# A change to a kernel

A Trainium2 kernel in raw Bass. Each change is traced through the code before it is run; then its result is given, and at the end why.

## The inputs

From the reference program:

~~~python
kernel_name = 'mk_metaformer_d4_conv_nhwc768_r4_90e6b5'
~~~

The reference program's inputs, by name, type and shape:

~~~text
x: float32 [1, 16, 16, 192]
L0_conv_wq: float32 [12, 16, 192]
L0_conv_bq: float32 [12, 16]
L0_conv_wk: float32 [12, 16, 192]
L0_conv_bk: float32 [12, 16]
L0_conv_wv: float32 [12, 16, 192]
L0_conv_bv: float32 [12, 16]
L0_conv_rel_pos_h: float32 [31, 16]
L0_conv_rel_pos_w: float32 [31, 16]
L0_conv_proj_w: float32 [192, 192]
L0_conv_proj_b: float32 [192]
L0_ffn_Wg: float32 [192, 8]
L0_ffn_W1: float32 [8, 192, 768]
L0_ffn_b1: float32 [8, 768]
L0_ffn_W2: float32 [8, 768, 192]
L0_ffn_b2: float32 [8, 192]
L1_conv_qkv_w: float32 [192, 576]
L1_conv_qkv_b: float32 [576]
L1_conv_proj_w: float32 [192, 192]
L1_conv_proj_b: float32 [192]
L1_conv_rel_pos_h: float32 [63, 16]
L1_conv_rel_pos_w: float32 [63, 16]
L1_ffn_Wr: float32 [192, 8]
L1_ffn_br: float32 [8]
L1_ffn_Wfc: float32 [8, 192, 768]
L1_ffn_bfc: float32 [8, 768]
L1_ffn_Wproj: float32 [8, 768, 192]
L1_ffn_bproj: float32 [8, 192]
L2_conv_qkv_w: float32 [192, 576]
L2_conv_qkv_b: float32 [576]
L2_conv_proj_w: float32 [192, 192]
L2_conv_proj_b: float32 [192]
L2_conv_rel_pos_h: float32 [63, 16]
L2_conv_rel_pos_w: float32 [63, 16]
L2_ffn_ln1_w: float32 [192]
L2_ffn_ln2_w: float32 [192]
L2_ffn_c_attn_w: float32 [576, 192]
L2_ffn_c_proj_w: float32 [192, 192]
L2_ffn_w_g: float32 [8, 192]
L2_ffn_c_fc: float32 [8, 192, 768]
L2_ffn_c_proj_e: float32 [8, 768, 192]
L3_conv_gate_w: float32 [8, 192]
L3_conv_w1: float32 [8, 768, 192]
L3_conv_b1: float32 [8, 768]
L3_conv_w2: float32 [8, 192, 768]
L3_conv_b2: float32 [8, 192]
L3_conv_ws1: float32 [768, 192]
L3_conv_bs1: float32 [768]
L3_conv_ws2: float32 [192, 768]
L3_conv_bs2: float32 [192]
L3_ffn_Wg_s: float32 [1, 192, 384]
L3_ffn_Wu_s: float32 [1, 192, 384]
L3_ffn_Wd_s: float32 [1, 384, 192]
L3_ffn_Wg_r: float32 [8, 192, 384]
L3_ffn_Wu_r: float32 [8, 192, 384]
L3_ffn_Wd_r: float32 [8, 384, 192]
L3_ffn_W_router: float32 [192, 8]
L3_ffn_expert_bias: float32 [8]
~~~

## The kernel

This version passes the check below. Parts that the changes do not touch are left out, as marked.

~~~python
from contextlib import ExitStack
import concourse.bass as bass
from concourse import mybir
F32 = mybir.dt.float32
F32R = mybir.dt.float32r
U32 = mybir.dt.uint32
ALU = mybir.AluOpType
ACT = mybir.ActivationFunctionType
AX = mybir.AxisListType
P = 128
SIDE = 16
T = SIDE * SIDE
TT = T // P
C = 192
KC = 2
CH = C // KC
CR = C - P
NH = 12
HD = C // NH
SLOT = 64
PAIRS = NH // 2
GROUPS = NH // 4
REL = 2 * SIDE - 1
RELS = 2 * REL
RELW = RELS * NH
RELH = RELW // KC
E = 8
HB = 3
SB = 2
SC = 2 * SB
CAP = 64
NEG = -3.0e38
CONST = {}
# ... lines 34 to 38 left out
CONST_W = _at
ATTN = (dict(rel=True, eps=1e-6), dict(rel=True, eps=1e-6), dict(rel=True, eps=1e-6), dict(rel=False, eps=1e-5))
MOE = (
# ... lines 42 to 47 left out
BASE = [sum(m["n"] for m in MOE[:i] if not m["cap"]) for i in range(len(MOE) + 1)]
EP = E // 2
SHIFT = (0, 0, 0, 0, 1)
USED = ((0, 0), (4, 4), (8, 8), (9, 9), (14, 13))
FUNC = {"relu": ACT.Relu, "gelu_tanh": ACT.Gelu_apprx_tanh, "gelu": ACT.Gelu, "glu": ACT.Silu}
BLOCKS = (("attn", 0), ("moe", 0), ("attn", 1), ("moe", 1), ("attn", 2), ("attn", 3), ("moe", 2), ("moe", 3), ("moe", 4))
LN_WEIGHT = {("attn", 3): 0, ("moe", 2): 1}
def metaformer_kernel(nc, a, out):
    ctx = ExitStack()
    with ctx:
        def sb(name, shape, dt=F32):
            return ctx.enter_context(nc.sbuf_tensor(name, shape, dt))
        def sem(name):
            return ctx.enter_context(nc.semaphore(name))
# ... lines 62 to 86 left out
        relall = att_rel[:, 0:TT * RELW].rearrange("p (t r n) -> p t r n", t=TT, r=RELS)
        rel = att_rel[:, TT * RELW:TT * RELW + TT * 2 * SIDE * NH].rearrange("p (t a r n) -> p t a r n", t=TT, a=2, r=SIDE)
        q_st = sb("q_st", [P, TT, NH, SLOT], F32R)
        k_st = sb("k_st", [P, TT, NH, SLOT], F32R)
# ... lines 91 to 140 left out
        scratch = nc.dram_tensor("rel_scratch", [3, T, RELW], F32, kind="Internal").ap()
        bank = [ctx.enter_context(nc.psum_tensor(f"bank{i}", [P, 512], F32)) for i in range(8)]
        B_QT0, B_QK, B_REL, B_V = (0, 2), (1, 2), (3, 4, 5, 6), 7
        B_KT, B_QT = (0, 1, 2), (3, 4, 5)
        B_S, B_PT, B_O, B_PROJ = ((6, 7), (0, 1)), (2, 3), (4, 5, 4), (6, 7)
        B_H, B_Y, B_R, B_B2 = (0, 1, 2), (3, 4), 5, 6
        B_LN, B_WARM = (7, 6), 0
        B_XD, B_HP, B_HT, B_YP, B_SUM = (0, 1), ((0, 1), (2, 3)), (5, 6), 7, 4
# ... lines 149 to 160 left out
        f_ready = sem("qk_full_ready")
        qr_psum, qr_dve, qr_act = sem("rel_rows_psum"), sem("rel_rows_dve"), sem("rel_rows_act")
        var_ready, rstd_ready, xn_ready = sem("var_ready"), sem("rstd_ready"), sem("xn_ready")
        xT_psum, xT_act, xT_dve = sem("xT_psum"), sem("xT_act"), sem("xT_dve")
# ... lines 165 to 194 left out
        def w1_cols(w, b):
            w = w[:, :] if len(w.shape) == 2 else w[:, :, :].rearrange("p k n -> p (k n)")
            return w.rearrange("p (k n) -> p k n", k=KC)[:, :, b * 2 * P:(b + 1) * 2 * P]
        def ln_bank(t, rows):
            return bank[B_LN[t]][0:rows, 0:KC * P].rearrange("p (k n) -> p k n", k=KC)
        def keys_of(n, t):
            return (t + 1) * P if n == 3 else T
        def scores_bank(n, p, t):
            return bank[B_S[p % 2][t]][:, :].rearrange("p (h k) -> p h k", h=2)[:, :, 0:keys_of(n, t)]
        def looped(m):
            return (MOE[m]["n"] - 1) // 2
        def split_count(m):
            return m + 1 if m < 2 else m
        def rel_ap(i, t, along):
            step_h, step_w = SIDE * RELW, RELW
            if along == 0:
                first_at, step_h = t * (SIDE // TT) * NH, step_h + NH
            else:
                first_at, step_w = REL * NH, step_w + NH
            return bass.AP(scratch.tensor, i * T * RELW + t * P * RELW + first_at,
                           [[step_h, SIDE // TT], [step_w, SIDE], [1, SIDE * NH]])
        def sides(n):
            return 1 if n == 0 else 2
        def kw_bank(i, row):
            return bank[B_REL[i]][row:row + SIDE, 0:3 * P].rearrange("p (a k) -> p a k", a=3)
        def kw_rows(i, head, row):
            return kT[row:row + SIDE, 3 * (i // 2):3 * (i // 2) + 3, head, (i % 2) * P:(i % 2 + 1) * P]
        def rel_row(head):
            return SLOT * (1 - head)
        def high_low(tile, t):
            return tile[:, t].rearrange("p n (g s) -> p n g s", s=HD)
        def rel_slots(t, part, first):
            return q_st[:, t].rearrange("p (a h) s -> p a h s", h=2)[:, :, ::-1, part * 32 + first * SIDE:part * 32 + 2 * SIDE]
        def rel_values(t, first):
            return rel[:, t, first:2].rearrange("p a r n -> p (a r) n").rearrange("p s (a h) -> p a h s", h=2)
        block = ctx.enter_context(nc.Block())
        @block.sync
        def _(sp):
            def load_expert(m, j, i):
                e = 2 * j + i
                s = e if m == 2 else (i + SHIFT[m]) % 2
                first = isinstance(j, int) and j == 0
                last = 2 * j + BASE[m] + i - 1
                two_slots = s < 2 and not (first and m in (0, 3))
                if s in (4, 5):
                    sp.wait_ge(qk_psum, 3 * TT)
                elif s in (6, 7):
                    sp.wait_ge(s_psum, len(ATTN) * PAIRS * TT)
                    sp.wait_ge(proj_psum, len(ATTN) * TT)
                elif m == 3 and first:
                    sp.wait_ge(yp_psum, 1)
                elif two_slots:
# ... lines 247 to 254 left out
            def load_attn(i):
                if i:
                    sp.dma_start(wqkv[:, i], a[f"A{i}_wqkv"]).then_inc(aw_in[i], 16)
                if ATTN[i]["rel"]:
                    sp.dma_start(bq_col[:, i], a[f"A{i}_bq"]).then_inc(aw_in[i], 16)
                    sp.dma_start(reltab[:, i], a[f"A{i}_reltab"]).then_inc(aw_in[i], 16)
                    sp.dma_start(bqkv[:, i], a[f"A{i}_bqkv"].partition_broadcast(P)).then_inc(aw_in[i], 16)
                    sp.dma_start(bproj[:, i], a[f"A{i}_bproj"].partition_broadcast(P)).then_inc(aw_in[i], 16)
                sp.dma_start(wproj[:, i], a[f"A{i}_wproj"]).then_inc(aw_in[i], 16)
            def load_small(m):
                sp.dma_start(wr[0:a[f"M{m}_wr"].shape[0], m], a[f"M{m}_wr"]).then_inc(mw_in[m], 16)
                if MOE[m]["rbias"]:
                    for t in range(TT):
                        sp.dma_start(rbias[:, m // 4, t], a[f"M{m}_rbias"].partition_broadcast(P)).then_inc(mw_in[m], 16)
                if MOE[m]["b"]:
                    n = MOE[m]["n"]
                    k = (0, 1, None, 2)[m]
                    sp.dma_start(b1[:, k, 0:n * 2 * HB], a[f"M{m}_b1"]).then_inc(mw_in[m], 16)
                    sp.dma_start(b2[0:n, k], a[f"M{m}_b2"]).then_inc(mw_in[m], 16)
# ... lines 274 to 279 left out
            for kind, n in BLOCKS:
                if kind == "attn":
                    if ATTN[n]["rel"]:
                        for t in range(TT):
                            sp.wait_ge(rel_dve, TT * n + t + 1)
# ... lines 285 to 288 left out
                        for t in range(TT):
                            sp.wait_ge(rel_out[t], 16 * (n + 1))
                            for along in range(sides(n)):
                                sp.dma_start(rel[:, t, 1 - along].rearrange("p r n -> p (r n)"), rel_ap(n, t, along))\
                                    .then_inc(rel_in[t], 16)
                    if n < 2:
# ... lines 295 to 322 left out
        def _(pool):
            def ln(n):
                pool.wait_ge(var_ready, n + 1)
                pool.tensor_tensor(rstd[:, :], var_eps[:, :], minus_half[:, :], ALU.pow).then_inc(rstd_ready, 1)
# ... lines 327 to 356 left out
            def split(m, j, i):
                s = (i + SHIFT[m]) % 2
                g = 2 * j + BASE[m] + i
                very_first = isinstance(g, int) and g == 0
                pool.wait_ge(w2_in[s], 16 * (j + USED[m][s] + 1))
                for b in range(SB):
# ... lines 363 to 407 left out
        def _(act):
            def x_transposed(k, weight):
                kind, n = BLOCKS[k]
                split_too = kind == "moe" and not MOE[n]["cap"]
                rows = P if split_too else CH
                for t in range(TT if split_too else 0):
# ... lines 414 to 424 left out
            def attn(n):
                if ATTN[n]["rel"]:
                    for t in range(TT):
                        act.wait_ge(rel_psum, 4 * n + 2 * t + 2)
# ... lines 429 to 454 left out
                for b in range(3):
                    act.wait_ge(qT_psum, 3 * n + b + 1)
                    act.activation(qT[0:SLOT, 2 * b:2 * b + 2, 0, :],
                                   bank[B_QT[b]][0:SLOT, :].rearrange("p (a t) -> p a t", a=2), ACT.Copy).then_inc(qT_act, 1)
                if ATTN[n]["rel"]:
                    for t in range(TT):
                        act.wait_ge(rel_in[t], 16 * sum(sides(i) for i in range(n + 1)))
                        act.activation(rel_slots(t, 0, 2 - sides(n)), rel_values(t, 2 - sides(n)), ACT.Copy).then_inc(rel_hi_ready, 1)
                    for b in range(3):
                        act.wait_ge(qr_psum, 3 * n + b + 1)
                        act.activation(qT[0:SLOT, 2 * b:2 * b + 2, 1, :],
                                       bank[B_KT[b]][0:SLOT, :].rearrange("p (a t) -> p a t", a=2), ACT.Copy).then_inc(qr_act, 1)
                def exps(p):
                    for t in range(TT):
                        act.wait_ge(nmax_ready, 2 * (n * PAIRS + p) + t + 1)
                        for h in range(2):
                            act.activation(probs[:, p % 2, t, h, 0:keys_of(n, t)], scores_bank(n, p, t)[:, h], ACT.Exp,
                                           bias=nmax[:, p % 2, t, h:h + 1],
                                           accum_out=rsum[:, p % 2, t, h:h + 1]).then_inc(exp_ready, 1)
                def outputs(g):
                    act.wait_ge(o_psum, n * PAIRS + 2 * (g + 1))
                    act.activation(oT[:, g, :], bank[B_O[g]][:, 0:T], ACT.Copy).then_inc(o_ready, 1)
                exps(0)
                exps(1)
                for p in range(PAIRS):
                    act.wait_ge(pT_psum, n * PAIRS + p + 1)
                    act.activation(pT[:, p % 2, 0].rearrange("p h t -> p (h t)"), bank[B_PT[0]][:, :], ACT.Copy).then_inc(pT_act, 1)
                    if p + 2 < PAIRS:
                        exps(p + 2)
                    if p and p % 2 == 0:
                        outputs(p // 2 - 1)
                outputs(GROUPS - 1)
            def split(m, j, i, b):
                s = (i + SHIFT[m]) % 2
                if b == 0:
                    act.wait_ge(w1_in[s], 16 * (j + USED[m][s] + 1))
                act.activation(w1_cols(w1_hi, b), w1_cols(w1[s], b), ACT.Copy).then_inc(w1_hi_ready, 1)
            def places():
                act.wait_ge(xd_psum, 1)
                act.activation(xdT[:, 0], bank[B_XD[0]][0:CH, :], ACT.Copy, scale=lnw[:, 1, 0:1]).then_inc(xd_act, 1)
                def gelu(ep):
                    for b in range(2):
                        act.wait_ge(hp_psum, 2 * ep + b + 1)
                        if ep and b:
                            act.wait_ge(hpT_psum, 2 * ep)
                        act.activation(hplace[:, b * 384:(b + 1) * 384], bank[B_HP[ep % 2][b]][:, 0:384], ACT.Gelu)\
                            .then_inc(hp_ready, 1)
                gelu(0)
                act.wait_ge(combT_psum, 2)
                act.activation(combT[:, 2:4, :].rearrange("p a t -> p (a t)"), bank[B_HT[1]][:, :], ACT.Copy).then_inc(combT_act, 1)
                for ep in range(EP):
                    act.wait_ge(hpT_psum, 2 * ep + 1)
                    act.activation(hplaceT[:, 0:384], bank[B_HT[0]][:, 0:384], ACT.Copy).then_inc(hpT_act, 1)
                    if ep + 1 < EP:
                        gelu(ep + 1)
            def moe(m, k):
                cfg = MOE[m]
                def logit_exps():
                    act.wait_ge(negm_ready, m + 1)
                    for t in range(TT):
                        act.activation(expl[:, t, :], logits[:, t, :], ACT.Exp, bias=nmax_l[:, t:t + 1]).then_inc(expl_ready, 1)
                if cfg["b"]:
                    act.wait_ge(mw_in[m], {0: 48, 1: 80, 3: 48}[m])
                def expert(j, i, last=False):
                    g = BASE[m] + i
                    for b in range(HB):
                        act.wait_ge(h_psum, 3 * (2 * j + g) + b + 1)
                        if cfg["act"] == "glu":
                            act.activation(silu_g[:, b, :], bank[B_H[b]][:, 0:T], ACT.Silu).then_inc(silu_ready, 1)
                        elif not cfg["b"]:
                            act.activation(hid[:, 2 * b:2 * b + 2, :].rearrange("p c t -> p (c t)"), bank[B_H[b]][:, :],
                                           FUNC[cfg["act"]]).then_inc(h_ready, 1)
                        else:
                            kb = (0, 1, None, 2)[m]
                            for c in range(2):
                                at = (2 * j + i) * 2 * HB + 2 * b + c
                                ins = act.activation(hid[:, 2 * b + c, :], bank[B_H[b]][:, c * T:(c + 1) * T],
                                                     FUNC[cfg["act"]], bias=b1[:, kb, bass.ds(at, 1)])
                            ins.then_inc(h_ready, 1)
                        if not cfg["split2"] and not last:
                            split(m, j + i, 1 - i, b)
                    for b in range(HB if cfg["split2"] and not last else 0):
                        split(m, j + i, 1 - i, b)
                if cfg["cap"]:
                    logit_exps()
                    return places()
                expert(0, 0)
                logit_exps()
                expert(0, 1)
                if cfg["b"]:
                    kb = (0, 1, None, 2)[m]
                    act.wait_ge(gT_psum, kb + 1)
                    act.activation(gT[0:cfg["n"], :], bank[B_R][0:cfg["n"], T:2 * T], ACT.Copy).then_inc(gT_ready, 1)
                with act.Fori(1, looped(m)) as j:
                    for i in range(2):
                        expert(j, i)
                if cfg["n"] > E:
                    expert(E // 2, 0, last=True)
                else:
                    expert(E // 2 - 1, 0)
                    expert(E // 2 - 1, 1, last=True)
            def onehot_rows(src):
                for head in range(2):
                    row = rel_row(head)
                    act.activation(kT[row:row + SLOT, :, head, :], src[row:row + SLOT, :].unsqueeze(1).broadcast_to([SLOT, PAIRS, T]),
                                   ACT.Copy).then_inc(hotT_ready, 1)
            k = 0
            for kind, n in BLOCKS:
                if kind == "moe" and n != 2:
                    for b in range(HB):
                        split(n, 0, 0, b)
                if (kind, n) == ("attn", 1):
                    act.wait_ge(s_psum, PAIRS * TT)
                    act.wait_ge(hotT_ready, 3)
                    onehot_rows(hotT)
                x_transposed(k, LN_WEIGHT.get((kind, n)))
                if kind == "attn":
                    if n == 0:
                        act.wait_ge(hot_psum, 1)
                        onehot_rows(bank[B_QT0[0]][:, T:2 * T])
                        act.activation(hotT[:, :], bank[B_QT0[0]][:, T:2 * T], ACT.Copy).then_inc(hotT_ready, 1)
                    attn(n)
                else:
                    moe(n, k)
                k += 1
        @block.tensor
        def _(pe):
            def x_transposed(k, n):
                wide = P if BLOCKS[k][0] == "moe" and BLOCKS[k][1] != 2 else CH
                stay_warm(9 if BLOCKS[k] == ("attn", 3) else 5)
                if k == 0:
                    pe.wait_ge(ident_in, 16)
                for t in range(TT):
                    pe.wait_ge(xn_ready, 2 * n + t + 1)
                    for c in range(KC):
                        ins = pe.transpose(bank[B_LN[t]][0:wide, c * P:(c + 1) * P], xn[:, t, c * wide:(c + 1) * wide], ident)
                    ins.then_inc(xT_psum, 1)
                stay_warm(2 if BLOCKS[k][0] == "moe" else 1)
            def stay_warm(times, b=B_WARM):
                for _ in range(times):
                    pe.matmul(bank[b][:, 0:T], warm[:, 0:P], warm[:, :], start=True, stop=True)
            def attn(n, k):
                if n == 0:
                    pe.wait_ge(wqkv0_in, 16)
                else:
                    pe.wait_ge(aw_in[n], 96 if ATTN[n]["rel"] else 32)
                pe.wait_ge(xT_act, k + 1)
                pe.wait_ge(xT_dve, k + 1)
                if ATTN[n]["rel"]:
                    for h in range(KC):
                        for c in range(KC):
                            ins = pe.matmul(bank[B_QT0[h]][0:CH, 0:T], wqkv[:, n, c, h * CH:(h + 1) * CH],
                                            xT[0:CH, c, :], start=(c == 0), stop=(c == KC - 1))
                        ins.then_inc(qTs_psum, 1)
                def values(*tiles):
                    for t in tiles:
                        for c in range(KC):
                            ins = pe.matmul(bank[B_V][:, t * C:(t + 1) * C], xT[0:CH, c, t * P:(t + 1) * P],
                                            wqkv[:, n, c, 2 * C:3 * C], start=(c == 0), stop=(c == KC - 1))
                        ins.then_inc(v_psum, 1)
                if ATTN[n]["rel"]:
                    values(0)
                    if n == 0:
                        pe.wait_ge(aw_in[0], 80)
                    pe.wait_ge(qTs_ready, 2 * (n + 1))
                    for t in range(TT):
                        for h in range(KC):
                            cols = sides(n) * REL * NH // 2
                            pe.matmul(bank[B_REL[2 * t + h]][:, 0:cols], qTs[:, h, t * P:(t + 1) * P], reltab[:, n, 0:cols],
                                      start=True, stop=True).then_inc(rel_psum, 1)
                    if n == 0:
                        pe.wait_ge(hot_ready, 2 * TT)
                        for t in range(TT):
                            ins = pe.transpose(bank[B_QT0[0]][:, T + t * P:T + (t + 1) * P], hot_st[:, t, :], ident)
                        ins.then_inc(hot_psum, 1)
                    values(1)
                for t in range(TT):
                    for c in range(KC):
                        ins = pe.matmul(bank[B_QK[t]][:, 0:2 * C], xT[0:CH, c, t * P:(t + 1) * P], wqkv[:, n, c, 0:2 * C],
                                        start=(c == 0), stop=(c == KC - 1))
                    ins.then_inc(qk_psum, 1)
                if not ATTN[n]["rel"]:
                    values(0, 1)
                if n == 0:
                    pe.wait_ge(rel_dve, TT)
                    pe.wait_ge(rel_act, TT)
                    for i in range(4):
                        half, key_rows = i // 2, range(i % 2 * (SIDE // 2), (i % 2 + 1) * (SIDE // 2))
                        for kh in key_rows:
                            tokens = qTs[:, half, :].rearrange("p (h w) -> p w h", w=SIDE)[:, kh, :]
                            offsets = reltab[:, 0, (REL + SIDE - 1 - kh) * NH // 2:(REL + 2 * SIDE - 1 - kh) * NH // 2]\
                                .rearrange("p (r a h) -> p h r a", r=SIDE, h=2)
                            for head in range(2):
                                row = rel_row(head)
                                at = (kh - key_rows[0]) * SIDE
                                ins = pe.matmul(kw_bank(i, row)[:, :, at:at + SIDE].rearrange("p a k -> p k a"), tokens,
                                                offsets[:, head], start=True, stop=True)
                        ins.then_inc(kw_psum, 1)
                if n == 0:
                    pe.wait_ge(pool_ready, 2)
                    pe.wait_ge(hotT_ready, 3)
                pe.wait_ge(k_ready, TT * (n + 1))
                for b in range(3):
                    for p in range(2):
                        for t in range(TT):
                            h = 2 * (2 * b + p)
                            ins = pe.transpose(bank[B_KT[b]][:, p * T + t * P:p * T + (t + 1) * P],
                                               k_st[:, t, h:h + 2, :].rearrange("p h s -> p (h s)").bitcast(F32), ident)
                    ins.then_inc(kT_psum, 1)
                if n == 0:
                    pe.wait_ge(kw_act, 8)
                    pe.wait_ge(kw_dve, 8)
                pe.wait_ge(q_ready, TT * (n + 1))
                for b in range(3):
                    for p in range(2):
                        for t in range(TT):
                            h = 2 * (2 * b + p)
                            ins = pe.transpose(bank[B_QT[b]][:, p * T + t * P:p * T + (t + 1) * P],
                                               q_st[:, t, h:h + 2, :].rearrange("p h s -> p (h s)").bitcast(F32), ident)
                    ins.then_inc(qT_psum, 1)
                pe.wait_ge(v_ready, n + 1)
                stay_warm(3 if n < 3 else 0, B_V)
                if ATTN[n]["rel"]:
                    pe.wait_ge(kT_act, 3 * (n + 1))
                    pe.wait_ge(kT_dve, 3 * (n + 1))
                    if n == 0:
                        pe.wait_ge(rowhot_ready, 2 * TT)
                    for t in range(TT):
                        pe.wait_ge(q_rel_ready, TT * n + t + 1)
                        for b in range(3):
                            for p in range(2):
                                h = 2 * (2 * b + p)
                                ins = pe.transpose(bank[B_KT[b]][:, p * T + t * P:p * T + (t + 1) * P],
                                                   q_st[:, t, h:h + 2, :].rearrange("p h s -> p (h s)").bitcast(F32), ident)
                            if t == TT - 1:
                                ins.then_inc(qr_psum, 1)
                def scores(p):
                    b = p // 2
                    if p == 0:
                        pe.wait_ge(kT_act, 3 * (n + 1))
                        pe.wait_ge(kT_dve, 3 * (n + 1))
                        if n < 2:
                            pe.wait_ge(hotT_ready, 3 + 2 * n)
                    if p % 2 == 0:
                        pe.wait_ge(qT_act, 3 * n + b + 1)
                        pe.wait_ge(qT_dve, 3 * n + b + 1)
                    if p < 3 and ATTN[n]["rel"]:
                        ready = (1, 2, 3)[p]
                        pe.wait_ge(qr_act, 3 * n + ready)
                        pe.wait_ge(qr_dve, 3 * n + ready)
                    for t in range(TT):
                        for h in range(2):
                            ins = pe.matmul(scores_bank(n, p, t)[:, h], qT[:, p, h, t * P:(t + 1) * P], kT[:, p, h, 0:keys_of(n, t)],
                                            start=True, stop=True)
                        ins.then_inc(s_psum, 1)
                def project(g):
                    pe.wait_ge(o_ready, GROUPS * n + g + 1)
                    for t in range(TT):
                        ins = pe.matmul(bank[B_PROJ[t]][:, 0:C], oT[:, g, t * P:(t + 1) * P], wproj[:, n, g, :],
                                        start=(g == 0), stop=(g == GROUPS - 1))
                        if g == GROUPS - 1:
                            ins.then_inc(proj_psum, 1)
                scores(0)
                scores(1)
                def probs_transposed(p):
                    if p:
                        pe.wait_ge(pT_act, n * PAIRS + p)
                        pe.wait_ge(pT_dve, n * PAIRS + p)
                    for t in range(TT):
                        if p == 0 and t == 0:
                            pe.wait_ge(p_ready_dve, n + 1)
                        else:
                            pe.wait_ge(p_ready, (TT * PAIRS - 1) * n + TT * p + t)
                        for h in range(2):
                            for kt in range(keys_of(n, t) // P):
                                ins = pe.transpose(bank[B_PT[kt]][:, h * T + t * P:h * T + (t + 1) * P],
                                                   probs[:, p % 2, t, h, kt * P:(kt + 1) * P], ident)
                    ins.then_inc(pT_psum, 1)
                def values_summed(p):
                    pe.wait_ge(pT_act, n * PAIRS + p + 1)
                    pe.wait_ge(pT_dve, n * PAIRS + p + 1)
                    if p == 4:
                        pe.wait_ge(o_ready, GROUPS * n + 1)
                    for kt in range(TT):
                        for h in range(2):
                            row = 32 * ((2 * p + h) % 4)
                            first_q = kt * P if n == 3 else 0
                            ins = pe.matmul(bank[B_O[p // 2]][row:row + 32, first_q:T], v_st[:, kt, 2 * p + h, :],
                                            pT[:, p % 2, kt, h, first_q:T], start=(kt == 0), stop=(kt == TT - 1),
                                            skip_group_check=(n == 3))
                    ins.then_inc(o_psum, 1)
                pe.wait_ge(qT_act, 3 * (n + 1))
                pe.wait_ge(qT_dve, 3 * (n + 1))
                if ATTN[n]["rel"]:
                    pe.wait_ge(qr_act, 3 * (n + 1))
                    pe.wait_ge(qr_dve, 3 * (n + 1))
                stay_warm(2 if n == 3 else 1, B_PT[0])
                for p in range(PAIRS):
                    if p == 0:
                        probs_transposed(0)
                        scores(2)
                        continue
                    if p + 2 < PAIRS:
                        pe.wait_ge(p_ready, (TT * PAIRS - 1) * n + TT * p + 1)
                        scores(p + 2)
                    probs_transposed(p)
                    values_summed(p - 1)
                    if p + 2 >= PAIRS:
                        project(p + 2 - PAIRS)
                values_summed(PAIRS - 1)
                project(GROUPS - 1)
            def places():
                stay_warm(5)
                pe.wait_ge(sel_ready, 1)
                earlier, ones = consts[:, CONST["earlier"]], consts[:, CONST["ones"]]
                pe.matmul(bank[B_R][:, 64:64 + E], earlier, sel[:, 0, :], start=True, stop=True)
                pe.matmul(bank[B_R][:, 64 + E:64 + 2 * E], ones, sel[:, 0, :], start=True, stop=False)
                pe.matmul(bank[B_R][:, 64 + E:64 + 2 * E], earlier, sel[:, 1, :], start=False, stop=True)\
                    .then_inc(pos_psum, 1)
                stay_warm(2)
                for t in range(TT):
                    pe.wait_ge(disp_ready, t + 1)
                    for c in range(KC):
                        ins = pe.matmul(bank[B_XD[c]][0:CH, :], xn[:, t, c * CH:(c + 1) * CH], disp[:, t],
                                        start=(t == 0), stop=(t == TT - 1))
                ins.then_inc(xd_psum, 1)
                def up(ep):
                    for ab in range(2):
                        s = 2 * ep + ab
                        times = (USED[2][s] if s < 2 else 0) + 1
                        pe.wait_ge(w1_in[s], 16 * times)
                        pe.wait_ge(w2_in[s], 16 * times)
                    for b in range(2):
                        for c in range(KC):
                            for ab in range(2):
                                e = 2 * ep + ab
                                ins = pe.matmul(bank[B_HP[ep % 2][b]][ab * CAP:(ab + 1) * CAP, 0:384],
                                                xdT[:, c, e * CAP:(e + 1) * CAP],
                                                w1[e][0:CH, c * 768 + b * 384:c * 768 + (b + 1) * 384],
                                                start=(c == 0), stop=(c == KC - 1))
                        ins.then_inc(hp_psum, 1)
                def add(ep):
                    pe.wait_ge(yp_ready, ep + 1)
                    if ep == 0:
                        pe.wait_ge(combT_act, 1)
                        pe.wait_ge(combT_dve, 1)
                    for t in range(TT):
                        ins = pe.matmul(bank[B_SUM][:, t * C:(t + 1) * C], combT[:, ep, t * P:(t + 1) * P], yplace[:, :],
                                        start=(ep == 0 and t == 0), stop=(ep == EP - 1), skip_group_check=True)
                    if ep == EP - 1:
                        ins.then_inc(sum_psum, 1)
                pe.wait_ge(xd_act, 1)
                pe.wait_ge(xd_dve, 1)
                up(0)
                for t in range(TT):
                    pe.wait_ge(comb_ready, t + 1)
                for b in range(2):
                    for p in range(2):
                        for t in range(TT):
                            ep = 2 * b + p
                            ins = pe.transpose(bank[B_HT[b]][:, p * T + t * P:p * T + (t + 1) * P],
                                               comb[:, t, ep * P:(ep + 1) * P], ident)
                    ins.then_inc(combT_psum, 1)
                for ep in range(EP):
                    if ep + 1 < EP:
                        up(ep + 1)
                    for b in range(2):
                        pe.wait_ge(hp_ready, 2 * ep + b + 1)
                        if ep == 0 and b == 0:
                            pe.wait_ge(combT_dve, 1)
                        if ep == 0 and b == 1:
                            pe.wait_ge(combT_act, 1)
                        for c in range(HB):
                            ins = pe.transpose(bank[B_HT[b]][:, c * P:(c + 1) * P],
                                               hplace[:, (b * HB + c) * P:(b * HB + c + 1) * P], ident)
                        ins.then_inc(hpT_psum, 1)
                    if ep:
                        add(ep - 1)
                    for c in range(2 * HB):
                        if c == 0:
                            pe.wait_ge(hpT_act, ep + 1)
                        if c == HB:
                            pe.wait_ge(hpT_dve, ep + 1)
                        for ab in range(2):
                            ins = pe.matmul(bank[B_YP][ab * CAP:(ab + 1) * CAP, 0:C],
                                            hplaceT[:, c * P + ab * CAP:c * P + (ab + 1) * CAP],
                                            w2[2 * ep + ab][:, c * C:(c + 1) * C],
                                            start=(c == 0), stop=(c == 2 * HB - 1))
                    ins.then_inc(yp_psum, 1)
                add(EP - 1)
            def moe(m, k):
                cfg = MOE[m]
                pe.wait_ge(mw_in[m], {0: 48, 1: 80, 2: 32, 3: 48, 4: 48}[m])
                def router():
                    pe.wait_ge(xT_act, k + 1)
                    pe.wait_ge(xT_dve, k + 1)
                    for t in range(TT):
                        for c in range(KC):
                            rows = CH if cfg["cap"] else (P, CR)[c]
                            ins = pe.matmul(bank[B_R][:, t * E:(t + 1) * E], xT[0:rows, c, t * P:(t + 1) * P],
                                            wr[0:rows, m, c, :], start=(c == 0), stop=(c == KC - 1))
                    ins.then_inc(r_psum, 1)
                def expert(j, i):
                    g = BASE[m] + i
                    s = (i + SHIFT[m]) % 2
                    glu = cfg["act"] == "glu"
                    very_first = isinstance(j, int) and j == 0 and i == 0
                    if very_first:
                        pe.wait_ge(xT_lo_ready, TT * split_count(m))
                    for b in range(HB):
                        if very_first and b == 1:
                            router()
                        pe.wait_ge(w1_lo_ready, 3 * (2 * j + g) + b + 1)
                        for c2 in range(2):
                            at = (2 * b + c2) * P
                            for q, (w, xs) in enumerate(((w1_hi[:, 0, at:at + P], xT_hi[:, 0, :]),
                                                         (w1_hi[:, 0, at:at + P], xT_lo[:, :]),
                                                         (w1_hi[:, 1, at:at + P], xT_hi[:, 1, :]),
                                                         (w1_lo[:, 0, at:at + P], xT_hi[:, 0, :]),
                                                         (w1_lo[:, 1, at:at + P], xT_hi[:, 1, :]))):
                                ins = pe.matmul(bank[B_H[b]][:, c2 * T:(c2 + 1) * T], w, xs, start=(q == 0), stop=(q == 4))
                        ins.then_inc(h_psum, 1)
                    pe.wait_ge(w2_in[s], 16 * (j + USED[m][s] + 1))
                    pe.wait_ge(acc_done, 2 * (2 * j + g))
                    nc2 = HB if glu else 2 * HB
                    plain = nc2 - (SC if cfg["split2"] else 0)
                    for c in range(plain):
                        if glu:
                            pe.wait_ge(glu_ready, 3 * (2 * j + g - BASE[4]) + c + 1)
                        elif c % 2 == 0:
                            pe.wait_ge(h_ready, 3 * (2 * j + g) + c // 2 + 1)
                        for t in range(TT):
                            ins = pe.matmul(bank[B_Y[t]][:, 0:C], hid[:, c, t * P:(t + 1) * P], w2[s][:, c * C:(c + 1) * C],
                                            start=(c == 0), stop=(c == nc2 - 1), skip_group_check=cfg["split2"])
                            if c == nc2 - 1:
                                ins.then_inc(y_psum, 1)
                    for c in range(nc2 - plain):
                        if c % 2 == 0:
                            pe.wait_ge(hid_lo_ready, SB * (2 * j + g) + c // 2 + 1)
                            pe.wait_ge(w2_lo_ready, SB * (2 * j + g) + c // 2 + 1)
                        for t in range(TT):
                            tok = slice(t * P, (t + 1) * P)
                            out = bank[B_Y[t]]
                            pe.matmul(out[:, 0:2 * C], hid_hi[:, c, tok], w2_hl[:, c].rearrange("p a n -> p (a n)"),
                                      start=False, stop=(c == SC - 1), skip_group_check=True)
                            ins = pe.matmul(out[:, 0:C], hid_lo[:, c, tok], w2_hl[:, c, 0], start=False, stop=(c == SC - 1),
                                            skip_group_check=True)
                            if c == SC - 1:
                                ins.then_inc(y_psum, 1)
                        if c == 1:
# ... lines 905 to 937 left out
        def _(dve):
            own = [0]
            def then(ins):
                own[0] += 1
                ins.then_inc(dve_own, 1)
            def settle():
                dve.wait_ge(dve_own, own[0])
# ... lines 945 to 964 left out
            def x_transposed(k, weight):
                kind, n = BLOCKS[k]
                split_too = kind == "moe" and not MOE[n]["cap"]
                rows = P if split_too else CH
                for t in range(TT if split_too else 0):
# ... lines 970 to 981 left out
            def attn(n):
                src = tln if n == 3 else x
                scale = float(HD) ** -0.5
                heads = "p (h d) -> p h d"
                if ATTN[n]["rel"]:
                    dve.wait_ge(aw_in[n], 96 if n else 80)
                    then(dve.tensor_scalar(bq4[:, :], bqkv[:, n, 0:C], scale, None, ALU.mult))
# ... lines 989 to 995 left out
                def values():
                    dve.wait_ge(v_psum, TT * (n + 1))
                    for t in range(TT):
                        vp = bank[B_V][:, t * C:(t + 1) * C].rearrange(heads, h=NH)
                        if ATTN[n]["rel"]:
                            ins = dve.tensor_tensor(v_st[:, t, :, 0:HD], vp, bqkv[:, n, 2 * C:3 * C].rearrange(heads, h=NH), ALU.add)
                        else:
                            ins = dve.tensor_copy(v_st[:, t, :, 0:HD], vp)
                    ins.then_inc(v_ready, 1)
                if ATTN[n]["rel"]:
                    for t in range(TT):
                        dve.wait_ge(rel_psum, 4 * n + 2 * t + 1)
# ... lines 1008 to 1012 left out
                for t in range(TT):
                    dve.wait_ge(qk_psum, TT * n + t + 1)
                    kp, qp = bank[B_QK[t]][:, C:2 * C], bank[B_QK[t]][:, 0:C]
                    if ATTN[n]["rel"]:
                        dve.tensor_tensor(kf[:, t], kp, bqkv[:, n, C:2 * C], ALU.add).then_inc(f_ready, 1)
                        dve.scalar_tensor_tensor(qf[:, t], qp, scale, bq4[:, :], ALU.mult, ALU.add).then_inc(f_ready, 1)
# ... lines 1019 to 1026 left out
                    dve.tensor_tensor(high_low(q_st, t)[:, :, 2], qf[:, t].rearrange(heads, h=NH),
                                      high_low(q_st, t)[:, :, 0].bitcast(F32), ALU.subtract).then_inc(q_ready, 1)
                if not ATTN[n]["rel"]:
                    values()
                if n == 0:
# ... lines 1032 to 1044 left out
                for b in range(3):
                    dve.wait_ge(qT_psum, 3 * n + b + 1)
                    dve.tensor_copy(qT[SLOT:P, 2 * b:2 * b + 2, 1, :],
                                    bank[B_QT[b]][SLOT:P, :].rearrange("p (a t) -> p a t", a=2)).then_inc(qT_dve, 1)
                if ATTN[n]["rel"]:
                    for t in range(TT):
                        then(dve.tensor_tensor(xb[:, t, :], src[:, t, :], bproj[:, n, :], ALU.add))
                if ATTN[n]["rel"]:
                    for t in range(TT):
                        dve.wait_ge(rel_hi_ready, TT * n + t + 1)
                        dve.tensor_tensor(rel_slots(t, 1, 2 - sides(n)), rel_values(t, 2 - sides(n)),
                                          rel_slots(t, 0, 2 - sides(n)).bitcast(F32), ALU.subtract).then_inc(q_rel_ready, 1)
                    for b in range(3):
                        dve.wait_ge(qr_psum, 3 * n + b + 1)
                        dve.tensor_copy(qT[SLOT:P, 2 * b:2 * b + 2, 0, :],
                                        bank[B_KT[b]][SLOT:P, :].rearrange("p (a t) -> p a t", a=2)).then_inc(qr_dve, 1)
                def row_max(p, *tiles):
                    for t in tiles or range(TT):
                        dve.wait_ge(s_psum, 2 * (n * PAIRS + p) + t + 1)
                        s = scores_bank(n, p, t)
                        if n == 3:
                            mask = consts[:, CONST["causal"]].unsqueeze(1).broadcast_to([P, 2, P])
                            own_keys = s[:, :, t * P:(t + 1) * P]
                            then(dve.tensor_tensor(own_keys, own_keys, mask, ALU.add))
                            settle()
                        dve.tensor_reduce(nmax[:, p % 2, t, :], s, AX.X, ALU.max, negate=True).then_inc(nmax_ready, 1)
                def recip(p, t):
                    dve.wait_ge(exp_ready, 4 * (n * PAIRS + p) + 2 * (t + 1))
                    dve.reciprocal(rinv[:, p % 2, t], rsum[:, p % 2, t]).then_inc(rinv_ready, 1)
# ... lines 1074 to 1083 left out
                for p in range(PAIRS):
                    if p + 1 < PAIRS:
                        for t in range(TT):
                            recip(p + 1, t)
                    if p and p + 2 < PAIRS:
                        row_max(p + 2)
                    dve.wait_ge(pT_psum, n * PAIRS + p + 1)
# ... lines 1091 to 1102 left out
            def split(m, j, i, b):
                s = (i + SHIFT[m]) % 2
                dve.wait_ge(w1_hi_ready, 3 * (2 * j + BASE[m] + i) + b + 1)
                dve.tensor_tensor(w1_cols(w1_lo, b), w1_cols(w1[s], b), w1_cols(w1_hi, b).bitcast(F32), ALU.subtract)\
                    .then_inc(w1_lo_ready, 1)
            def moe(m):
# ... lines 1109 to 1130 left out
                for t in range(TT):
                    ins = dve.scalar_tensor_tensor(sel[:, t, :], iota, top_f[:, t, 1:2], first[:, t, :], ALU.is_equal, ALU.add)
                    if cfg["cap"] and t:
                        ins.then_inc(sel_ready, 1)
                    else:
# ... lines 1136 to 1164 left out
                def hidden(j, i, last=False):
                    for b in range(HB):
                        if cfg["act"] == "glu":
                            dve.wait_ge(silu_ready, 3 * (2 * j + i) + b + 1)
                            dve.tensor_tensor(hid[:, b, :], silu_g[:, b, :], bank[B_H[b]][:, T:2 * T], ALU.mult)\
                                .then_inc(glu_ready, 1)
                        if cfg["split2"] and b >= HB - SB:
                            part = b - (HB - SB)
                            sb2 = 2 * part
# ... lines 1174 to 1176 left out
                            dve.tensor_tensor(hid_lo[:, sb2:sb2 + 2, :], hid[:, 2 * b:2 * b + 2, :],
                                              hid_hi[:, sb2:sb2 + 2, :].bitcast(F32), ALU.subtract).then_inc(hid_lo_ready, 1)
                        if not cfg["split2"] and not last:
                            split(m, j + i, 1 - i, b)
                    for b in range(HB if cfg["split2"] and not last else 0):
                        split(m, j + i, 1 - i, b)
                def add(j, i):
                    g = BASE[m] + i
                    for t in range(TT if cfg["split2"] else 0):
                        dve.wait_ge(y_psum, 2 * (2 * j + g) + t + 1)
                        dve.scalar_tensor_tensor(x[:, t, :], bank[B_Y[t]][:, C:2 * C], gates[:, t, bass.ds(2 * j + i, 1)],
                                                 x[:, t, :], ALU.mult, ALU.add).then_inc(acc_part, 1)
                    for t in range(TT):
                        dve.wait_ge(y_psum, 2 * (2 * j + g) + t + 1)
                        if cfg["split2"]:
                            dve.wait_ge(acc_part, 2 * (2 * j + g) + t + 1)
                        dve.scalar_tensor_tensor(x[:, t, :], bank[B_Y[t]][:, 0:C], gates[:, t, bass.ds(2 * j + i, 1)],
                                                 x[:, t, :], ALU.mult, ALU.add).then_inc(acc_done, 1)
# ... lines 1195 to 1233 left out
            for k, (kind, n) in enumerate(BLOCKS):
# ... lines 1235 to 1241 left out
                else:
                    ln(nln, x, (ATTN if kind == "attn" else MOE)[n]["eps"], twice=kind == "moe", m=n if kind == "moe" else None,
                       src_at=at)
                nln += 1
                x_transposed(k, LN_WEIGHT.get((kind, n)))
                for b in range(1, HB if kind == "moe" and n != 2 else 1):
                    split(n, 0, 0, b)
                at = (attn if kind == "attn" else moe)(n)
def _layout(i):
    import numpy as np
    def rows(w):
        return np.ascontiguousarray(w.reshape(KC, CH, -1).transpose(1, 0, 2))
    def heads_padded(w):
        p = np.zeros((GROUPS, 4, 32, w.shape[1]), w.dtype)
        p[:, :, :HD] = w.reshape(GROUPS, 4, HD, -1)
        return np.ascontiguousarray(p.reshape(GROUPS, P, -1).transpose(1, 0, 2))
    def rel_table(th, tw, n):
        t = np.zeros((NH // KC, HD, RELS, NH // KC), th.dtype)
        tw = tw[:REL]
        both = np.concatenate([th[:REL], tw if n else tw[::-1]], 0).T
        for h in range(NH // KC):
            t[h, :, :, h] = both
        return np.ascontiguousarray(t.reshape(CH, RELH))
    def rows_twice(w):
        return np.ascontiguousarray(np.stack([w[:P], np.concatenate([w[P:], w[P:]], 0)], 1))
    def up_twice(w):
        return np.stack([rows_twice(v).reshape(P, -1) for v in w], 0)
    def up(w):
        return np.ascontiguousarray(w.reshape(w.shape[0], KC, CH, -1).transpose(0, 2, 1, 3).reshape(w.shape[0], CH, -1))
    def down(w):
        n = w.shape[0]
        return np.ascontiguousarray(w.reshape(n, -1, P, C).transpose(0, 2, 1, 3).reshape(n, P, -1))
    def cols(b):
        return np.ascontiguousarray(b.reshape(b.shape[0], -1, P).transpose(2, 0, 1).reshape(P, -1))
# ... lines 1276 to 1321 left out
def kernel(**inputs):
# ... lines 1323 to 1328 left out
    for name, v in _layout({k: _np.asarray(v) for k, v in inputs.items()}).items():
        v = _np.ascontiguousarray(v)
        arrays[f"in_{name}_dram"] = v
        args[name] = nc.dram_tensor(f"in_{name}_dram", v.shape, _mybir.dt.from_np(v.dtype), kind="ExternalInput").ap()
    out = nc.dram_tensor("out_dram", (T, C), F32, kind="ExternalOutput").ap()
# ... lines 1334 to 1337 left out
~~~

## The check

Each version is built for the chip and then run in the instruction-level simulator with its race detector on. The run must end, and the outputs must be finite and agree with the reference within bounds. A version can fail by a data race, a semaphore race, a deadlock, NaN or inf, wrong values, a read of memory that it has not written, or a refusal by the build. The simulator fills memory that was never written with NaN and refuses most reads of bytes that still belong to an earlier tile.

## Change 1, to the kernel above

~~~diff
--- before.py
+++ after.py
@@ -698,10 +698,9 @@
                     if p % 2 == 0:
                         pe.wait_ge(qT_act, 3 * n + b + 1)
                         pe.wait_ge(qT_dve, 3 * n + b + 1)
-                    if p < 3 and ATTN[n]["rel"]:
-                        ready = (1, 2, 3)[p]
-                        pe.wait_ge(qr_act, 3 * n + ready)
-                        pe.wait_ge(qr_dve, 3 * n + ready)
+                        if ATTN[n]["rel"]:
+                            pe.wait_ge(qr_act, 3 * n + b + 1)
+                            pe.wait_ge(qr_dve, 3 * n + b + 1)
                     for t in range(TT):
                         for h in range(2):
                             ins = pe.matmul(scores_bank(n, p, t)[:, h], qT[:, p, h, t * P:(t + 1) * P], kT[:, p, h, 0:keys_of(n, t)],
~~~

### Trace

1. The diff has one hunk, in `scores(p)` on the tensor queue. It removes the waits on `qr_act` and `qr_dve` for p = 0, 1, 2 (targets 3n+1, 3n+2, 3n+3). It adds waits under `if p % 2 == 0:` for p = 0, 2, 4 with targets 3n+1, 3n+2, 3n+3. No buffer, shape or operand changes. The tiles behind these semaphores are `qT` and banks `B_KT` = (0, 1, 2). The scores go to `B_S` = ((6, 7), (0, 1)).

2. Does each score matmul still find its `qT` data? `act.activation(qT[0:SLOT, 2 * b:2 * b + 2, 1, :], ...)` and the DVE copy `qT[SLOT:P, 2 * b:2 * b + 2, 0, :]` fill pairs 2b and 2b+1, then raise `qr_act` and `qr_dve`. For n = 0, p = 0 and 1 need b = 0, and p = 0 waits for 1. p = 2 and 3 need b = 1, and p = 2 waits for 2. p = 4 and 5 need b = 2, and p = 4 waits for 3. For n = 1 the targets are 4, 5, 6, and for n = 2 they are 7, 8, 9. The `qT` reads are covered on every trip.

3. Can the new waits be met? ACT and DVE each increment once per b, three times per rel block. Their waits on `qr_psum` (3n+b+1) are fed by transposes that the tensor queue issues before `scores(0)`. No cycle arises. The increments come from one engine per semaphore, in order, so no semaphore race arises either. For n = 3 `ATTN[n]["rel"]` is false and nothing is waited for, as before.

4. Did the old waits also guard a bank? The q-with-rel transposes write `bank[B_KT[b]]`, which is banks 0, 1, 2. ACT reads rows 0 to 63 of `bank[B_KT[b]]` and DVE reads rows 64 to 127, all 512 columns, after `qr_psum`. `scores_bank(n, p, t)` is `bank[B_S[p % 2][t]]`. p = 0 writes banks 6 and 7. p = 1 writes bank 0 at t = 0 and bank 1 at t = 1. So `scores(1)` overwrites the banks that hold b = 0 and b = 1 of these transposes. The old target for p = 1, `ready` = 2, was exactly "bank 1 has been read".

5. n = 0 by hand in the new code. `scores(0)` waits for `kT_act` and `kT_dve` at 3, `hotT_ready` at 3, `qT_act` and `qT_dve` at 1, and `qr_act` and `qr_dve` at 1. That proves the bank 0 copies complete. Four matmuls go to banks 6 and 7. Then `scores(1)`: p % 2 is 1, so the block is skipped, and p is not 0, so no wait is met. t = 0 writes bank 0, which is free. t = 1 writes bank 1, while `qr_act` and `qr_dve` are known only to be at least 1. The copies of b = 1 follow those of b = 0 on each queue and need not have started.

6. Is there another path from those copies to the matmul into bank 1? The waits before `scores(0)` that follow the transposes are the ones listed in step 5. `qT_act` at 1 is raised before ACT's `qr` loop. `q_rel_ready`, waited for by the transposes, is raised by DVE before its `qr` copies. `kT_act` and `kT_dve` concern the earlier K transposes. The waits `pe.wait_ge(qr_act, 3 * (n + 1))` and `pe.wait_ge(qr_dve, 3 * (n + 1))` come after both `scores(0)` and `scores(1)`. Nothing closes the question: the PE write and the ACT and DVE reads of bank 1 are unordered. The same holds for n = 1 (only 4 proven, 5 needed) and n = 2 (7 proven, 8 needed).

7. What does the overlap amount to? The Trainium skill's PSUM page says the hardware does not arbitrate between TensorE and a reader in one bank and quadrant, and asks for a semaphore guard by bank. Here even the bytes coincide: the scores cover the columns the copies read. If the matmul came first, `qT` for pairs 2 and 3 would take score values in place of transposed q.

8. Remaining places. `stay_warm(..., B_PT[0])` and `probs_transposed(0)` write banks 2 and 3 after the full `qr` waits at 3(n+1), so bank 2 is safe. `scores(2)` and later also follow those waits. The bank 0 write at p = 1 is covered by the p = 0 wait.

9. Weighing: data coverage and progress close. The bank 1 reuse in `scores(1)`, t = 1, at n = 0 has lost its guard, and the missing order exists on every schedule. Wrong values are only a possible consequence and would be seen later. The forecast is a data race on bank 1 between the score matmul and the copies of `bank[B_KT[1]]`.

Verdict before the run: it fails with a data race (chance of passing: 3 in 100).

### Result

The version failed with a data race.

~~~text
PsumBankConflict: PSUM bank conflict (core 0): PE WRITE(bank1) and the earlier Activation READ(bank1) both use PSUM bank 1, partitions 0-31, and nothing orders them: the earlier instruction is Activation instruction #28 and engine PE is only synchronized with Activation instructions through #27.
Prior Instruction I-766 : ACT Activation wait:S[rel_rows_psum]>=2 out=[dt.float32r@qT_set+1280:[[3072, 64], [512, 2], [1, 256]]] in=[dt.float32@bank1_set:[[512, 64], [1, 512]], 0, 1, 0] func=ActivationFunctionType.Copy  update:S[rel_rows_act]++1
Current Instruction I-1998 :  PE Matmult out=[dt.float32@bank1_set:[[512, 128], [1, 256]]] in=[dt.float32r@kT_set+512:[[3072, 128], [1, 256]], dt.float32r@qT_set+640:[[3072, 128], [1, 128]]] start_tensor_calc=True stop_tensor_calc=True tile_size=(128, 128) tile_position=(0, 0) 
~~~

## Why change 1 failed

Another version passed the same check. Against the failing version:

~~~diff
--- before.py
+++ after.py
@@ -698,9 +698,9 @@
                     if p % 2 == 0:
                         pe.wait_ge(qT_act, 3 * n + b + 1)
                         pe.wait_ge(qT_dve, 3 * n + b + 1)
-                        if ATTN[n]["rel"]:
-                            pe.wait_ge(qr_act, 3 * n + b + 1)
-                            pe.wait_ge(qr_dve, 3 * n + b + 1)
+                    if p < 2 and ATTN[n]["rel"]:
+                        pe.wait_ge(qr_act, 3 * n + p + 1)
+                        pe.wait_ge(qr_dve, 3 * n + p + 1)
                     for t in range(TT):
                         for h in range(2):
                             ins = pe.matmul(scores_bank(n, p, t)[:, h], qT[:, p, h, t * P:(t + 1) * P], kT[:, p, h, 0:keys_of(n, t)],
~~~

The deciding rule comes from the message and the PSUM page: two engines must be ordered on one bank and quadrant. After the rel transposes, `bank[B_KT[b]]` (banks 0, 1, 2) is read by ACT rows 0 to 63 and DVE rows 64 to 127. `scores_bank(0, 1, 1)` is `bank[B_S[1][1]]`, also bank 1.

In `scores(p)` the failing version waits for `qr_act` and `qr_dve` only under `if p % 2 == 0:`. At n = 0, `scores(0)` proves 1, the b = 0 copy, and `scores(1)` waits for nothing more. I-766 is the b = 1 copy: `rel_rows_psum` >= 2, output at `qT_set+1280` = 2·512 + 256. I-1998 is p = 1, h = 0, t = 1: `kT_set+512`, `qT_set+640`. PE is synchronized with ACT through #27, likely the b = 0 copy, and needs #28. The DVE pair is likely open too, but the message does not name it.

The repair's `pe.wait_ge(qr_act, 3 * n + p + 1)` and its `qr_dve` twin give 2 at p = 1, which is a real cure. Its p = 2 needs no wait, since `3 * (n + 1)` is awaited before `scores(2)`.

A chip is exposed: the PSUM page reports an error and mostly wrong read data when such accesses overlap. Whether they overlap in time was not run.

The trace in hindsight. The forecast was right, by the reported cause. Steps 4 and 5 decided it: the old p = 1 target of 2 freed bank 1, and the new block is skipped at p = 1. Recounted: banks 6 and 7 at p = 0, banks 0 and 1 at p = 1, proven 1, 4, 7 against needed 2, 5, 8. The message settles the ACT side at n = 0. The DVE side and n = 1 and 2 stay argued from the code, not run. The passing version has none of these gaps, because its p = 1 wait covers both semaphores for each rel block. The copies that raise `kT_act` and `kT_dve` (step 6) are in left-out lines, but the printed PE waits for both at `3 * (n + 1)` stand before the rel transposes, so those semaphores cannot prove the later copies of bank 1.

To carry over. When waits are regrouped by the data they deliver, check separately whether each old wait also freed a PSUM bank that the same step overwrites, and compare its old target with the last reader of that bank.
